# A change to a kernel

A Trainium2 kernel in raw Bass. Each change is traced through the code before it is run; then its result is given, and at the end why.

## The inputs

From the reference program:

~~~python
kernel_name = 'mk_prb_d2_jaxref_r4_2d0a06'
~~~

The reference program's inputs, by name, type and shape:

~~~text
L0_attn_seq_embeddings: float32 [8, 1024, 256]
L0_attn_in_proj_w: float32 [1024, 256]
L0_attn_conv_w: float32 [512, 1, 4]
L0_attn_conv_b: float32 [512]
L0_attn_x_proj_w: float32 [96, 512]
L0_attn_dt_proj_w: float32 [512, 64]
L0_attn_dt_proj_b: float32 [512]
L0_attn_A_log: float32 [512, 16]
L0_attn_D: float32 [512]
L0_attn_out_proj_w: float32 [256, 512]
L0_attn_ffn_w1: float32 [1024, 256]
L0_attn_ffn_b1: float32 [1024]
L0_attn_ffn_w2: float32 [256, 1024]
L0_attn_ffn_b2: float32 [256]
L0_ffn_scores: float32 [1024, 8]
L0_ffn_expert_weights: float32 [1024, 2]
L0_ffn_top_experts: int32 [1024, 2]
L0_ffn_w1: float32 [256, 2048]
L0_ffn_w2: float32 [2048, 256]
L1_attn_qkv_w: float32 [256, 768]
L1_attn_qkv_b: float32 [768]
L1_attn_w1_write: float32 [256, 64]
L1_attn_w2_write: float32 [256, 64]
L1_attn_w1_read: float32 [256, 64]
L1_attn_w2_read: float32 [256, 64]
L1_attn_memv_w: float32 [256, 256]
L1_attn_memv_b: float32 [256]
L1_attn_memg_w: float32 [256, 16]
L1_attn_memg_b: float32 [16]
L1_attn_mem_scale: float32 [16]
L1_attn_out_w: float32 [256, 256]
L1_attn_out_b: float32 [256]
L1_attn_J: float32 [6, 6]
L1_attn_decays: float32 [16]
L1_ffn_W1: float32 [1024, 256]
L1_ffn_b1: float32 [1024]
L1_ffn_W2: float32 [256, 1024]
L1_ffn_b2: float32 [256]
L1_ffn_scale: float32 []
~~~

## The kernel

This version passes the check below. Parts that the changes do not touch are left out, as marked.

~~~python
from contextlib import ExitStack
import concourse.bass as bass
from concourse import mybir
F32 = mybir.dt.float32
F32R = mybir.dt.float32r
BF16 = mybir.dt.bfloat16
ALU = mybir.AluOpType
ACT = mybir.ActivationFunctionType
AX_X = mybir.AxisListType.X
P = 128
B, S, D = 8, 1024, 256
NT = S // P
KD = D // P
HALF = 512
NC = S // HALF
TC = HALF // P
DI, NS, DTR, NCONV = 512, 16, 64, 4
MI = DI // P
FF = 1024
MF = FF // P
ME = 2048 // P
H, DH, NG = 16, 16, 8
VC = 2 * (DH + 1)
VW = 64
SLOTS = 3
VP = 32
VC1 = DH + 1
NPQ = 21
FCH = 3
FR = 7 * H
# ... lines 31 to 39 left out
    at, out = 0, {}
# ... lines 41 to 47 left out
def ring_plan(units, orders=None):
    plan, owner, turn = {}, {}, {"a": {}, "v": {}}
    for name, _, drainers in units if orders is None else ():
        for who in drainers:
# ... lines 52 to 54 left out
        for who, order in orders.items():
# ... lines 56 to 58 left out
    for n, (name, banks, drainers) in enumerate(units):
        need = {"a": 0, "v": 0}
        for bank in banks:
            for who, k in owner.get(bank, {}).items():
                need[who] = max(need[who], k)
        mine = {who: turn[who][name] for who in drainers}
        for bank in banks:
            owner[bank] = mine
        assert name not in plan
        plan[name] = (banks, n + 1, need, mine)
# ... lines 69 to 88 left out
MD = MI // ND
# ... lines 90 to 93 left out
DECAY_BANKS = (2, 3, 4, 5)
SIDE_BANKS = (6, 7)
MOE_BANKS = (2, 3, 4)
W_SLOTS = 6
# ... lines 98 to 141 left out
    at, out = 0.0, []
    for i in range(NH + 2):
        at = max(at, float(i * STEPS))
        for unit in side_units(i):
# ... lines 146 to 152 left out
def put(table, at, task, end=NH * STEPS):
# ... lines 154 to 209 left out
    for unit in prelude_units() + [u for u, _, _ in SIDE]:
# ... lines 211 to 217 left out
def max_chunks():
    return [(it, ch) for it in range(NT) for ch in range(it // TC + 1)]
def exp_chunks():
    return [(jt, ch) for ch in range(NC) for jt in range(TC * (ch + 1))]
def max_width(it, ch):
# ... lines 223 to 237 stand in the diff
        width = 2 * exp_width(jt, ch)
        if at + width > RING_COLS:
            at = 0
        need = max([n // 2 + 1 for n, (a, w, _) in enumerate(plan) if n >= len(plan) - 24 and a < at + width
                    and at < a + w], default=0)
        plan.append((at, width, need))
        at += width
    return plan
EXPS_AT = exps_plan()
# ... lines 247 to 421 stand in the diff
    ctx = ExitStack()
    with ctx:
        def sb(name, shape, dt=F32, where=ctx):
            return where.enter_context(nc.sbuf_tensor(name, shape, dt))
        def sem(name):
            return ctx.enter_context(nc.semaphore(name))
# ... lines 428 to 431 left out
        def place(at, *buffers):
# ... lines 433 to 460 left out
        xm1, delta1, du1, h0, _ = place(
            par1_at, ("xm1", [P, MI, HALF]), ("delta1", [P, MI, HALF]), ("du1", [P, MI, HALF]), ("h0", [P, MF, HALF]))
        yT, _ = place(raw_at, ("yT", [P, MI, HALF]))
        moe2, moe_h, _ = place(par1_at, ("moe2", [P, ME, D]), ("moe_h", [P, 3, HALF]))
        moe1, _ = place(par1_at + 3 * MI * HALF * 4, ("moe1", [P, KD, ME * P]))
        xm, delta, du, gate = (xm0, xm1), (delta0, delta1), (du0, du1), (gate0, gate1)
# ... lines 467 to 469 left out
        (w_l1, x_row, xn1, xT, ident_b, mask_b, ln1_stats, ln1_mv, ln1_rstd, l1_at) = place(
            arena_at, ("w_l1", [P, W_COLS - L0_COLS]), ("x_row", [P, NT, D]), ("xn1", [P, NT, D]),
            ("xT", [P, 2, KD, S + 1]), ("ident_b", [P, P], BF16), ("mask_b", [P, P], BF16),
            ("ln1_stats", [P, NT, 6]), ("ln1_mv", [P, NT, 2]), ("ln1_rstd", [P, NT]))
        assert arena_at + 4 * (W_COLS - L0_COLS) <= after_scan
        def weight(name, k=None):
            a, b = W_AT[name]
            v = w_l0[:, a:b] if b <= L0_COLS else w_l1[:, a - L0_COLS:b - L0_COLS]
# ... lines 478 to 492 stand in the diff
            ("feat_r", [P, TC, NPQ * H]), ("gsum", [FR, FCH, 1 + HALF]))
        linesT, jlines, _ = place(lines_at, ("linesT", [6 * H, HALF]), ("jlines", [P, TC, H, 6]))
        square, _ = place(lines_at, ("square", [P, TC, 2 * H, 6]))
        prod = xn1[0:FR, 0:FCH * HALF // D, :].rearrange("p a d -> p (a d)").rearrange("p (c n) -> p c n", c=FCH)
        g1, g2, h_at = place(body_at, ("g1", [P, KD, FF]), ("g2", [P, MF, D]))
        h1, _ = place(h_at, ("h1", [P, MF, HALF]))
        zT, _ = place(h_at, ("zT", [P, KD, S]))
        ps = ctx.enter_context(nc.psum_tensor("ps", [P, 8, 512], F32))
# ... lines 501 to 562 left out
        ring_filled = sem("ring_filled")
        drained_a = sem("drained_a")
        drained_v = sem("drained_v")
        xn_done = sem("xn_done")
# ... lines 567 to 572 stand in the diff
        outer_done = sem("outer_done")
        lines_read = sem("lines_read")
        lines_sq = sem("lines_sq")
        lines_sqrt = sem("lines_sqrt")
# ... lines 577 to 599 left out
        def claim(plan, unit):
            banks, _, need, _ = plan[unit]
# ... lines 602 to 606 left out
        def full(eng, plan, unit):
            banks, ready, _, _ = plan[unit]
            eng.wait_ge(ring_filled, ready)
            return ps[:, banks[0]:banks[-1] + 1, :].rearrange("p b n -> p (b n)")
        def drained(eng, plan, unit, who):
            eng.wait_ge(drained_a if who == "a" else drained_v, plan[unit][3][who])
# ... lines 613 to 632 left out
        def wide(ap, middle):
# ... lines 634 to 648 left out
        def _(sp):
# ... lines 650 to 696 left out
            sp.wait_ge(x_kept, 16 * B)
            end_round(sp, 1, leader=True)
            plan = L1_PLAN
            sp.wait_ge(setup1_p, 1)
            for task in SP_ORDER:
# ... lines 702 to 720 stand in the diff
                        for who in "av":
                            drained(sp, plan, ("qk", n // 4, i, NC - 1), who)
# ... lines 723 to 729 stand in the diff
                            j = 2 * (n % 4) + half
                            for r, part in enumerate(order):
                                src = hi if part == "h" else lo
                                row = 64 * half + DH * r
                                sp.dma_start(dst[row:row + DH, slot, :].bitcast(F32),
                                             src[DH * j:DH * (j + 1), :].bitcast(F32)).then_inc(signal[slot], 16)
                elif kind == "maxima":
                    for who in "av":
                        drained(sp, plan, ("mt", n), who)
                    for row, part in ((48, neg_hi), (49, neg_lo)):
                        sp.dma_start(qs[row:128:64, n % SLOTS, :].bitcast(F32).rearrange("h (i t) -> h i t", i=NT),
                                     part.bitcast(F32)).then_inc(neg_in[n % SLOTS], 16)
                elif kind == "resid":
                    if n:
                        sp.wait_ge(out_left, 16 * (NT // 2) * n)
                    sp.dma_start(x_row[:, :, :], resid[n + 1].rearrange("(t p) d -> p t d", p=P)).then_inc(resid_in, 16)
# ... lines 746 to 753 left out
        def _(pe):
            mm, tp = nc.tensor.matmul, nc.tensor.transpose
# ... lines 756 to 761 left out
            def side(unit):
                kind, j = unit[0], unit[1]
                bank = claim(L0_PLAN, unit)
                half = slice((j % NC) * HALF, (j % NC + 1) * HALF)
# ... lines 766 to 946 left out
            def dense(unit):
# ... lines 948 to 967 left out
                elif kind == "pb":
                    t, w = unit[2], weight("tb", KD)
                    for k in range(KD):
                        mm(bank[:, 0:D], xT[:, b % 2, k, tokens(t)], w[:, k, 0:D], start=(k == 0), stop=(k == KD - 1),
                           skip_group_check=True)
# ... lines 973 to 999 left out
                elif kind == "zt":
                    c, k = unit[2:]
                    pe.wait_ge(z_done, NG * (b + 1))
                    for tt in range(TC):
                        last = tp(bank[:, tt * P:(tt + 1) * P], z[:, b % 2, TC * c + tt, k * P:(k + 1) * P], ident)
                elif kind == "wo":
                    w = weight("out", KD)
                    drained(pe, plan, ("zt", b, 2 * unit[2] // TC, KD - 1), "a")
                    for j in range(2):
                        t = 2 * unit[2] + j
                        for k in range(KD):
# ... lines 1011 to 1035 stand in the diff
                                  stop=(m == MF - 1))
                last.then_inc(ring_filled, 1)
            for unit in PE_ORDER:
                if unit[0] in ("sm", "mt", "st", "pv", "ot"):
                    attend(unit)
# ... lines 1041 to 1044 left out
        def _(act):
            def f(out_, in_, func, **kw):
                return nc.scalar.activation(out_, in_, func, **kw)
# ... lines 1048 to 1055 left out
            def norm_tile(b, t):
                act.wait_ge(scale_done, b + 1)
                act.wait_ge(offset_done, b + 1)
                f(x_row0[:, t, :], x_row0[:, t, :], ACT.Identity, scale=ln_rstd[:, t:t + 1],
                  bias=ln_shift[:, t:t + 1]).then_inc(norm_done, 1)
# ... lines 1061 to 1149 left out
            banks = len(DECAY_BANKS)
            for k in range(NH * STEPS):
# ... lines 1152 to 1163 left out
                f(state_bank(k), delta[j % 2][:, e * MD + d, :], ACT.Exp,
                  scale=neg_a[:, (e * MD + d) * NS + n:(e * MD + d) * NS + n + 1]).then_inc(decay_done, 1)
# ... lines 1166 to 1172 left out
            for task in ACT_ORDER:
                kind, n = task[0], task[1]
                if kind == "st":
                    both = full(act, plan, task).rearrange("p (i n) -> p i n", i=2)[:, :, 0:exp_width(*task[2:])]
                    at, width, used = EXPS_AT[EXP_AT[task[1:]]]
                    if used:
                        act.wait_ge(pt_read, used)
                    f(exps[:, at:at + width].rearrange("p (i n) -> p i n", i=2), both, ACT.Exp,
                      scale=float(DH) ** -0.5).then_inc(drained_a, 1)
                elif kind == "mt":
                    bank = full(act, plan, task)
                    if n:
                        act.wait_ge(neg_in[(n - 1) % SLOTS], 32 * ((n - 1) // SLOTS + 1))
                    f(neg_hi, bank[0:2 * NT, 0:P], ACT.Copy, scale=-1.0).then_inc(drained_a, 1)
                elif kind == "turn":
                    ch = task[2]
                    act.wait_ge(pt_read, UNITS // 2 * n + (TC // 2 if ch == 0 else UNITS // 2))
                    if n and ch == 0:
                        full(act, plan, ("ot", n - 1))
                    f(oT[:, ch * HALF:(ch + 1) * HALF], ps[:, PV_BANK, :], ACT.Copy).then_inc(oT_done, 1)
# ... lines 1193 to 1198 stand in the diff
                elif kind == "qk":
                    i, c = task[2:]
                    bank = full(act, plan, task)
                    for g in range(4 * n - SLOTS, 4 * n) if n and i + c == 0 else ():
                        act.wait_ge(q_in[g % SLOTS], loads(g, True))
                        act.wait_ge(k_in[g % SLOTS], loads(g, False))
                    col = 2 * i + n % 2
                    f((q_hi, k_hi)[i][:, c * HALF:(c + 1) * HALF], bank, ACT.Identity,
                      bias=param("qkb")[:, col:col + 1]).then_inc(drained_a, 1)
# ... lines 1208 to 1242 left out
        def _(dve):
# ... lines 1244 to 1371 left out
            scale, rate = param("scale"), param("decay")[0:FR, :]
            by_head = "p (h d) -> p h d"
            def attend(e):
                kind, g = e[0], e[1]
                h = 2 * (g % NG)
                if kind == "sm":
                    it, ch = e[2:]
# ... lines 1379 to 1399 left out
            for task in DVE_ORDER:
# ... lines 1401 to 1403 left out
                elif kind == "stats":
                    dve.wait_ge(x_loaded, 16 * (b + 1))
                    for t in (2 * task[2], 2 * task[2] + 1):
                        V.bn_stats(ln1_stats[:, t, :], xn1[:, t, :]).then_inc(stats_seen, 1)
                elif kind == "spread":
# ... lines 1409 to 1412 left out
                    V.tensor_scalar(ln1_rstd[:, :], ln1_mv[:, :, 1], EPS, None, ALU.add).then_inc(ln_var, 1)
                elif kind == "inverse":
                    dve.wait_ge(ln_sqrt, b + 1)
                    link("v", V.reciprocal(ln1_rstd[:, :], ln1_rstd[:, :]))
                elif kind == "normal":
# ... lines 1418 to 1423 stand in the diff
                    drained(dve, plan, task, "a")
                    V.scalar_tensor_tensor((q_lo, k_lo)[i][:, half], bank, param("qkb")[:, col:col + 1],
                                           (q_hi, k_hi)[i][:, half].bitcast(F32), ALU.add, ALU.subtract)\
                        .then_inc(drained_v, 1)
                elif kind == "pa":
# ... lines 1429 to 1432 left out
                    V.tensor_tensor(into[:, :, 0:DH], bank[:, 0:D].rearrange(by_head, h=H),
                                    param("vb").rearrange(by_head, h=H), ALU.add).then_inc(vals_done, 1)
                    V.tensor_tensor(gate_in[:, t, :], bank[:, 448:464], param("mgb"), ALU.add).then_inc(drained_v, 1)
# ... lines 1436 to 1464 left out
                elif kind == "fw":
# ... lines 1466 to 1470 left out
                        V.tensor_copy(gsum[:, ch, 0:1], gsum[:, ch, HALF:HALF + 1]).then_inc(gsum_set, 1)
                    dve.wait_ge(gsum_set, (b * NC + c) * FCH + ch + 1)
                    V.tensor_tensor_scan(gsum[:, ch, 1:], rate.broadcast_to([FR, HALF]), bank[0:FR, :],
                                         gsum[:, ch, 0:1], ALU.mult, ALU.add).then_inc(drained_v, 1)
                elif kind == "fr":
# ... lines 1476 to 1482 stand in the diff
                        .then_inc(drained_v, 1)
                elif kind == "ms":
                    tiles = slice(TC * task[2], TC * (task[2] + 1))
                    V.tensor_tensor(mem_in[:, tiles, :],
                                    full(dve, plan, task)[:, 0:TC * H].rearrange("p (t h) -> p t h", t=TC),
                                    wide(param("mscale"), TC), ALU.mult).then_inc(drained_v, 1)
                elif kind == "gate":
                    c = task[2]
                    tiles = slice(TC * c, TC * (c + 1))
                    dve.wait_ge(sig_done, NC * b + c + 1)
                    link("v", V.tensor_scalar(mem_in[:, tiles, :], mem_in[:, tiles, :], 1.0, None, ALU.add))
                    link("v", V.scalar_tensor_tensor(mem_in[:, tiles, :], gate_in[:, tiles, :], 1.0, mem_in[:, tiles, :],
                                                     ALU.add, ALU.mult))
                    link("v", V.reciprocal(mem_in[:, tiles, :], mem_in[:, tiles, :]))
                    link("v", V.tensor_reduce(gate8[:, tiles], mem_in[:, tiles, :], AX_X, ALU.add))
                    link("v", V.tensor_scalar(gate8[:, tiles], gate8[:, tiles], 1.0 / H, None, ALU.mult))
                    for t in range(TC * c, TC * (c + 1)):
# ... lines 1500 to 1513 stand in the diff
                elif kind == "o":
                    t = TC * task[2] + task[3]
                    bank = full(dve, plan, task)
                    dve.wait_ge(biased, b + 1)
                    V.tensor_tensor(x_row[:, t, :], bank[:, 0:D], x_row[:, t, :], ALU.add).then_inc(drained_v, 1)
                elif kind == "wo":
# ... lines 1520 to 1523 left out
                    V.tensor_tensor(both, bank.rearrange("p (t d) -> p t d", t=2), both, ALU.add).then_inc(drained_v, 1)
            end_round(dve, 2)
        @block.gpsimd
        def _(pool):
            G = nc.gpsimd
            def row_task(task):
                kind, j, i = task
                if kind == "du":
# ... lines 1532 to 1535 left out
                    pair = slice(i * MD, (i + 1) * MD)
# ... lines 1537 to 1573 left out
            for task in POOL_ORDER:
                kind, n = task[0], task[1]
                if kind == "select":
                    jt, ch = task[2:]
                    width = exp_width(jt, ch)
# ... lines 1579 to 1685 left out
    resid = nc.dram_tensor("resid", (B + 1, S, D), F32, kind="Internal").ap()
# ... lines 1687 to 1689 left out
~~~

## The check

Each version is built for the chip and then run in the instruction-level simulator with its race detector on. The run must end, and the outputs must be finite and agree with the reference within bounds. A version can fail by a data race, a semaphore race, a deadlock, NaN or inf, wrong values, a read of memory that it has not written, or a refusal by the build. The simulator fills memory that was never written with NaN and refuses most reads of bytes that still belong to an earlier tile.

## Change 1, to the kernel above

~~~diff
--- before.py
+++ after.py
@@ -223,15 +223,11 @@
     return min(HALF, (it + 1) * P - ch * HALF)
 def exp_width(jt, ch):
     return min(HALF, (ch + 1) * HALF - jt * P)
-MAX_LEAD = 16
-PV_LAG = 2
 UNITS = len(exp_chunks())
 ROW = NG * UNITS
 PAIRS = B * NG
 RING_COLS = 4 * S + HALF
 EXPS = [(g, jt, ch) for g in range(PAIRS) for jt, ch in exp_chunks()]
-PE_SHARE = 1.4
-TICK = 2.5
 def exps_plan():
     plan, at = [], 0
     for _, jt, ch in EXPS:
@@ -247,175 +243,213 @@
 EXP_AT = {e: n for n, e in enumerate(EXPS)}
 def last_exp(g):
     return ("st", g, NT - 1, NC - 1)
-def attention_times():
-    out = []
-    for g in range(PAIRS):
-        for k, (it, ch) in enumerate(max_chunks()):
-            out.append((g * UNITS + k - MAX_LEAD, ("sm", g, it, ch)))
-        out.append((g * UNITS + UNITS - 1 - MAX_LEAD + 2.25, ("mt", g)))
-        for k, (jt, ch) in enumerate(exp_chunks()):
-            u = g * UNITS + k
-            out.append((u + 0.5, ("st", g, jt, ch)))
-            if jt % 2:
-                out.append((u + PV_LAG + 0.75, ("pv", g, jt, ch)))
-        out.append((g * UNITS + UNITS - 1 + PV_LAG + 3.1, ("ot", g)))
-    return out
-def dense_units():
-    out = []
-    def add(name, cost, floor, *after):
-        out.append((name, cost, floor, after))
-    for b in range(B + 1):
-        first = b * ROW
-        if b:
-            for c in range(NC):
-                for k in range(KD):
-                    add(("zt", b - 1, c, k), 0.44, first + 8.0, *((("ms", b, NC - 1), 0),) if b < B else ())
-            for i in range(NT // 2):
-                add(("wo", b - 1, i), 1.72, first + 8.0, (("zt", b - 1, NC - 1, KD - 1), 0.9))
-        if b == B:
-            break
+WIDE_BANKS = ([4, 5], [6, 7])
+DENSE_BANKS = ([0], [1], [3])
+PV_BANK = 2
+SCORES = {P: 0.26, 2 * P: 0.32, 3 * P: 0.37, HALF: 0.43}
+LENGTH = {"xt": 0.55, "qk": 1.8, "pa": 1.6, "pb": 1.35, "lt": 0.5, "jw": 0.6, "fw": 0.5, "fr": 0.5, "ms": 2.2,
+          "zt": 0.55, "wo": 1.8, "e1": 0.35, "e2": 0.7, "f1": 1.85, "o": 3.55}
+EMPTY_A = {"xt": 0.61, "qk": 0.69, "pa": 0.55, "pb": 0.24, "lt": 0.6, "jw": 0.49, "zt": 0.6, "f1": 0.69, "mt": 0.27}
+EMPTY_V = {"qk": 0.75, "pa": 0.6, "pb": 0.43, "fw": 1.42, "fr": 0.75, "ms": 0.22, "e1": 0.75, "e2": 0.75, "o": 0.42,
+           "wo": 0.68, "mt": 0.28, "ot": 1.1}
+LEAD = 16
+LAG = 3
+SPANS = {"early": (-40, -26), "late": (-28, 4), "second": (12, 20), "mlp": (16, 90), "close": (8, 16)}
+def layer1_tasks():
+    tasks, before, place = {}, {}, {}
+    def add(engine, unit, length, tick, *after, late=0.06):
+        kind = (engine, unit[0])
+        tasks[(engine,) + unit] = (length, tick, [a for a in after + (before.get(kind),) if a], late)
+        before[kind] = (engine,) + unit
+    def spread(units, first, span):
+        total, at = sum(LENGTH[u[0]] for u in units), 0.0
+        for u in units:
+            place[u] = first + span[0] + (span[1] - span[0]) * at / total
+            at += LENGTH[u[0]]
+    def dense(unit, *after, a=(), v=()):
+        kind = unit[0]
+        add("p", unit, LENGTH[kind], place[unit], *after)
+        if kind in EMPTY_A:
+            add("a", unit, EMPTY_A[kind], place[unit], ("p",) + unit, *a)
+        if kind in EMPTY_V:
+            add("v", unit, EMPTY_V[kind], place[unit], (("a" if kind == "qk" else "p"),) + unit, *v)
+    def tiles(*kind):
+        return [kind + (c, k) for c in range(NC) for k in range(KD)]
+    def project(n):
         for i in range(2):
             for c in range(NC):
-                add(("qk", 2 * b + 1, i, c), 1.72, first + 13.5)
-        for k in range(KD):
-            for c in range(NC):
-                add(("e1", b, k, c), 0.86, first + 14.0, (("ms", b, NC - 1), 2.5))
-        for m in range(MF):
-            add(("f1", b, 0, m), 1.72, first + 16.0, (("e1", b, KD - 1, NC - 1), 0.9))
-        for q in range(MF // 2):
-            add(("e2", b, q), 0.86, first + 16.0, (("e1", b, KD - 1, NC - 1), 0))
-        for c in range(NC):
-            if c:
-                for m in range(MF):
-                    add(("f1", b, c, m), 1.72, first + 16.0, (("o", b, c - 1, TC - 1), 0))
-            for tt in range(TC):
-                add(("o", b, c, tt), 3.44, first + 16.0, (("f1", b, c, MF - 1), 3.6), (("e2", b, MF // 2 - 1), 0.9))
-    return [unit for b in range(B) for unit in before_row(b)] + out
-def before_row(b):
-    first, out = b * ROW, []
-    for c in range(NC):
-        for k in range(KD):
-            out.append((("xt", b, c, k), 0.44, first - 36.0, ()))
-    for i in range(2):
-        for c in range(NC):
-            out.append((("qk", 2 * b, i, c), 1.72, first - 31.0, ((("xt", b, c, KD - 1), 0.8),)))
-    for c in range(NC):
-        last = ("pb", b, TC * (c + 1) - 1)
-        out.append((("lt", b, c), 0.44, first - 30.0, ((last, 3.6),)))
-        out.append((("jw", b, c), 0.5, first - 30.0, ((("lt", b, c), 0.8),)))
-        for ch in range(FCH):
-            out.append((("fw", b, c, ch), 0.3, first - 30.0, ((("jw", b, c), 3.8),)))
-            out.append((("fr", b, c, ch), 0.3, first - 30.0, ((("jw", b, c), 3.8),)))
-        out.append((("ms", b, c), 2.7, first - 30.0, ((("fr", b, c, FCH - 1), 1.6),)))
-    for c in range(NC):
-        for t in range(TC * c, TC * (c + 1)):
-            after = ((("xt", b, NC - 1, KD - 1), 0.8),) + (((("o", b - 1, NC - 1, TC - 1), 0),) if b else ())
-            out.append((("pa", b, t), 1.56, first - 28.0, after))
-            out.append((("pb", b, t), 1.08, first - 28.0, after))
-    return out
-def dense_times():
-    left, done, now = dense_units(), {}, -40.0
-    while left:
-        best, soonest = None, None
-        for unit in left:
-            name, cost, floor, after = unit
-            if any(one not in done for one, _ in after):
-                continue
-            ready = max([floor] + [done[one][1] + lag for one, lag in after])
-            if ready <= now:
-                best = unit
-                break
-            if soonest is None or ready < soonest:
-                soonest = ready
-        if best is None:
-            now = soonest
-            continue
-        left.remove(best)
-        done[best[0]] = (now, now + best[1] / TICK)
-        now += best[1] / PE_SHARE
-    return done
-DENSE = dense_times()
-DENSE_DRAINS = {"xt": "a", "qk": "av", "pa": "av", "pb": "av", "lt": "a", "jw": "a", "fw": "v", "fr": "v", "ms": "v",
-                "zt": "a", "wo": "v", "e1": "v", "e2": "v", "f1": "a", "o": "v"}
-def ends(*name):
-    return DENSE[name][1]
-def engine_orders():
-    pe, act, dve, pool, sp = [], [], [], [], []
-    for at, unit in attention_times():
-        kind = unit[0]
-        pe.append((at, unit))
-        if kind == "sm":
-            dve.append((at + 0.35, unit))
-        elif kind == "mt":
-            act.append((at + 0.3, unit))
-            dve.append((at + 0.6, unit))
-            sp.append((at + 0.9, ("maxima", unit[1])))
-        elif kind == "st":
-            act.append((at + 0.35, unit))
-            if unit[2] // TC == unit[3]:
-                pool.append((at + 0.8, ("select",) + unit[1:]))
-        elif kind == "pv":
-            if unit[2] == TC * (unit[3] + 1) - 1:
-                act.append((at + 0.9, ("turn", unit[1], unit[3])))
-        elif kind == "ot":
-            dve.append((at + 0.4, unit))
-            pool.append((max(at + 1.2, ends("ms", unit[1] // NG, NC - 1) + 2.4), ("join", unit[1])))
-    for g in range(PAIRS):
-        sp.append((g * UNITS - 23.0, ("stack", g)))
-    for unit, (at, end) in DENSE.items():
-        pe.append((at, unit))
-        who = DENSE_DRAINS[unit[0]]
-        if "a" in who:
-            act.append((end + 0.3, unit))
-        if "v" in who:
-            dve.append((end + (0.8 if "a" in who else 0.4), unit))
+                a = [("s", "stack", g) for g in range(max(0, 4 * n - SLOTS), 4 * n)] if i + c == 0 else []
+                dense(("qk", n, i, c), ("a", "xt", n // 2, c, KD - 1), a=a)
+        for g in range(4 * n, 4 * n + 4):
+            add("s", ("stack", g), 8.8, g * UNITS - LEAD - 8, ("v", "qk", n, 1, NC - 1),
+                ("p",) + last_exp(g - SLOTS) if g >= SLOTS else None, late=2.6)
+    def pair(g):
+        b, first = g // NG, g * UNITS
+        for n, (it, ch) in enumerate(max_chunks()):
+            unit, width = ("sm", g, it, ch), max_width(it, ch)
+            add("p", unit, SCORES[width] + (0.2 if it // TC == ch else 0), first + n - LEAD,
+                ("s", "stack", g) if n == 0 else None)
+            add("v", unit, 0.18 + width / 492, first + n - LEAD, ("p",) + unit)
+        place["mt", g] = first + UNITS - LEAD
+        add("p", ("mt", g), 0.27, place["mt", g], ("v", "sm", g, NT - 1, NC - 1))
+        add("a", ("mt", g), EMPTY_A["mt"], place["mt", g], ("p", "mt", g), ("s", "maxima", g - 1) if g else None)
+        add("v", ("mt", g), EMPTY_V["mt"], place["mt", g], ("a", "mt", g))
+        add("s", ("maxima", g), 1.2, place["mt", g], ("v", "mt", g), late=2.0)
+        for n, (jt, ch) in enumerate(exp_chunks()):
+            unit, width, tick, lag = ("st", g, jt, ch), exp_width(jt, ch), first + n, first + n + LAG
+            used = EXPS_AT[EXP_AT[unit[1:]]][2]
+            add("p", unit, SCORES[width], tick, ("s", "maxima", g))
+            add("a", unit, 0.17 + width / 602, tick, ("p",) + unit, ("p", "pv") + EXPS[2 * used - 1] if used else None)
+            last = ("a",) + unit
+            if jt // TC == ch:
+                last = ("g", "select") + unit[1:]
+                add("g", ("select",) + unit[1:], 0.41, tick, ("a",) + unit)
+            if jt % 2:
+                turned = ("a", "turn") + ((g, 0) if ch else (g - 1, NC - 1))
+                add("p", ("pv",) + unit[1:], 0.08 + (exp_width(jt - 1, ch) + width) / 1180, lag, ("a",) + unit, last,
+                    ("v", "pa", b, jt), turned if jt == 1 and g + ch else None)
+            if jt == TC * (ch + 1) - 1:
+                add("a", ("turn", g, ch), 0.6, lag, ("p", "pv") + unit[1:], ("p", "ot", g - 1) if g and not ch else None)
+        add("p", ("ot", g), 0.9, first + UNITS + LAG, ("a", "turn", g, NC - 1))
+        add("v", ("ot", g), EMPTY_V["ot"], first + UNITS + LAG, ("p", "ot", g), ("g", "join", g - 1) if g else None)
+        add("g", ("join", g), 1.35, first + UNITS + LAG, ("v", "ot", g), ("v", "gate", b, NC - 1))
     for b in range(B):
         first = b * ROW
-        sp.append((first - 62.0, ("fetch", b)))
+        spread(tiles("xt", b) + [("qk", 2 * b, i, c) for i in range(2) for c in range(NC)], first, SPANS["early"])
+        spread([u for c in range(NC) for u in
+                [(kind, b, t) for t in range(TC * c, TC * (c + 1)) for kind in ("pa", "pb")] + [("lt", b, c), ("jw", b, c)]
+                + [(kind, b, c, ch) for ch in range(FCH) for kind in ("fw", "fr")] + [("ms", b, c)]],
+               first, SPANS["late"])
+        spread([("qk", 2 * b + 1, i, c) for i in range(2) for c in range(NC)], first, SPANS["second"])
+        spread([(kind, b, r) for kind in ("e1", "e2") for r in range(4)]
+               + [u for c in range(NC) for u in [("f1", b, c, m) for m in range(MF)] + [("o", b, c, t) for t in range(TC)]],
+               first, SPANS["mlp"])
+        spread(tiles("zt", b) + [("wo", b, i) for i in range(NT // 2)], first + ROW, SPANS["close"])
+    for b in range(B):
+        start = place["xt", b, 0, 0]
+        add("s", ("fetch", b), 0.6, start - 20, ("p", "ms", b - 1, NC - 1) if b else None, late=6.0)
         for i in range(NT // 2):
-            dve.append((first - 53.0 + i, ("stats", b, i)))
-            dve.append((first - 47.0 + i, ("normal", b, i)))
-        dve.append((first - 49.0, ("spread", b)))
-        act.append((first - 48.6, ("deviation", b)))
-        dve.append((first - 48.2, ("inverse", b)))
-        sp.append((first - 42.0, ("rows", b)))
-        for t in range(NT):
-            end = ends("pb", b, t)
-            pool.append((end + 0.8, ("outer", b, t)))
-            dve.append((end + 1.5, ("lines", b, t)))
+            add("v", ("stats", b, i), 0.9, start - 18, ("s", "fetch", b))
+        add("v", ("spread", b), 1.5, start - 14, ("v", "stats", b, NT // 2 - 1))
+        add("a", ("deviation", b), 2.8, start - 13, ("v", "spread", b))
+        add("v", ("inverse", b), 0.25, start - 12, ("a", "deviation", b))
+        for i in range(NT // 2):
+            add("v", ("normal", b, i), 0.9, start - 11, ("v", "inverse", b))
+        add("a", ("split", b), 0.33, start - 10, ("v", "normal", b, 0), ("s", "rows", b - 1, 1) if b else None)
+        add("v", ("split", b), 0.33, start - 9, ("a", "split", b))
+        for i in range(2):
+            add("s", ("rows", b, i), 3.8, start - 8, ("v", "split", b), ("p", "e2", b - 1, 3) if b else None,
+                late=3.0)
+        for c, k in [u[2:] for u in tiles("xt", b)]:
+            dense(("xt", b, c, k), ("v", "normal", b, 2 * c + 1), ("p", "f1", b - 2, NC - 1, MF - 1) if b > 1 else None)
+        project(2 * b)
+        project(2 * b + 1)
         for c in range(NC):
-            end = ends("pb", b, TC * (c + 1) - 1)
-            dve.append((end + 1.7, ("square", b, c)))
-            act.append((end + 2.1, ("length", b, c)))
-            dve.append((end + 2.5, ("unit", b, c)))
-            pool.append((end + 3.2, ("feat_r", b, c)))
-            pool.append((ends("jw", b, c) + 0.8, ("feat_w", b, c)))
-            end = ends("ms", b, c)
-            act.append((end + 0.8, ("logistic", b, c)))
-            dve.append((end + 1.2, ("gate", b, c)))
-            act.append((ends("f1", b, c, MF - 1) + 0.7, ("gelu", b, c)))
+            for t in range(TC * c, TC * (c + 1)):
+                n = NT * b + t
+                dense(("pa", b, t), ("a", "xt", b, NC - 1, KD - 1), ("p", "o", b - 1, NC - 1, TC - 1) if b else None,
+                      ("v", "gate", b - 1, NC - 1) if b else None, ("p", "zt", b - 2, NC - 1, KD - 1) if b > 1 else None,
+                      a=[("g", "outer", (n - TC) // NT, (n - TC) % NT)] if n >= TC else [])
+                dense(("pb", b, t), ("p", "pa", b, t))
+                add("g", ("outer", b, t), 1.1, place["pb", b, t], ("a", "pb", b, t),
+                    ("v", "lines", (n - 2) // NT, (n - 2) % NT) if n >= 2 else None)
+                add("v", ("lines", b, t), 1.1, place["pb", b, t], ("g", "outer", b, t))
+            at, n = place["lt", b, c], NC * b + c - 1
+            add("v", ("square", b, c), 1.92, at, ("v", "lines", b, TC * c + TC - 1),
+                ("g", "feat_w", n // NC, n % NC) if n >= 0 else None)
+            add("a", ("length", b, c), 2.9, at, ("v", "square", b, c))
+            add("v", ("unit", b, c), 2.65, at, ("a", "length", b, c))
+            dense(("lt", b, c), ("v", "unit", b, c))
+            dense(("jw", b, c), ("a", "lt", b, c))
+            free = ("p", "fr", b, c - 1, FCH - 1) if c else None
+            add("g", ("feat_r", b, c), 4.4, at, ("v", "unit", b, c), free)
+            add("g", ("feat_w", b, c), 4.4, at, ("a", "jw", b, c), free)
+            for ch in range(FCH):
+                dense(("fw", b, c, ch), ("g", "feat_w", b, c))
+                dense(("fr", b, c, ch), ("g", "feat_r", b, c), ("p", "fw", b, c, ch),
+                      v=[("v", "fw", b, c, ch), ("v", "split", b)] + ([("p", "ms", b, c - 1)] if c else []))
+            dense(("ms", b, c), ("v", "fr", b, c, FCH - 1))
+            add("a", ("logistic", b, c), 0.5, place["ms", b, c], ("v", "ms", b, c))
+            add("v", ("gate", b, c), 2.9, place["ms", b, c], ("a", "logistic", b, c), ("v", "pb", b, TC * c + TC - 1))
+        for kind in ("e1", "e2"):
+            for r in range(4):
+                dense((kind, b, r), ("s", "rows", b, 1), ("p", "ms", b, NC - 1))
+        at = place["e1", b, 0]
+        add("s", ("resid", b), 0.6, at - 10, ("s", "store", b - 1, NT // 2 - 1) if b else None, late=5.0)
+        add("v", ("bias", b), 2.3, at, ("s", "resid", b))
+        for c in range(NC):
+            for m in range(MF):
+                dense(("f1", b, c, m), ("v", "e1", b, 3), ("p", "o", b, 0, TC - 1) if c else
+                      ("p", "wo", b - 1, NT // 2 - 1) if b else None)
+            add("a", ("gelu", b, c), 6.2, place["o", b, c, 0] - 1, ("a", "f1", b, c, MF - 1))
+            for t in range(TC):
+                dense(("o", b, c, t), ("a", "gelu", b, c), ("v", "e2", b, 3), v=[("v", "bias", b)])
+        for c, k in [u[2:] for u in tiles("zt", b)]:
+            dense(("zt", b, c, k), ("g", "join", NG * b + NG - 1), ("p", "o", b, NC - 1, TC - 1),
+                  ("p", "ms", b + 1, NC - 1) if b + 1 < B else None)
         for i in range(NT // 2):
-            sp.append((ends("wo", b, i) + 1.0, ("store", b, i)))
-        loaded = ends("wo", b - 1, NT // 2 - 1) + 1.5 if b else -12.0
-        sp.append((loaded, ("resid", b)))
-        dve.append((loaded + 3.0, ("bias", b)))
-        assert loaded + 3.0 < ends("o", b, 0, 0)
-    return [[unit for _, unit in sorted(one, key=lambda x: x[0])] for one in (pe, act, dve, pool, sp)]
-PE_ORDER, ACT_ORDER, DVE_ORDER, POOL_ORDER, SP_ORDER = engine_orders()
-WIDE_BANKS = [[4, 5], [6, 7]]
-DENSE_BANKS = (0, 1, 3)
-PV_BANK = 2
+            dense(("wo", b, i), ("a", "zt", b, i // 2, KD - 1), v=[("v", "o", b, i // 2, i % 2 * 2 + 1)])
+            add("s", ("store", b, i), 0.6, place["wo", b, i], ("v", "wo", b, i), late=3.0)
+    for g in range(PAIRS):
+        pair(g)
+    return tasks
+def layer1_orders():
+    tasks = layer1_tasks()
+    pools = {"wide": [[0.0, banks] for banks in WIDE_BANKS], "dense": [[0.0, banks] for banks in DENSE_BANKS]}
+    missing, followers, ready, empties, needs = {}, {name: [] for name in tasks}, {}, {}, {}
+    for name in tasks:
+        if name[0] == "p" and name[1] != "pv":
+            empties[name[1:]] = [who for who in "av" if (who,) + name[1:] in tasks]
+            mine = [name] + [(who,) + name[1:] for who in "av"]
+            needs[name] = {a for who in empties[name[1:]] for a in tasks[(who,) + name[1:]][2] if a not in mine}
+            needs[name] -= set(tasks[name][2])
+    for name, (_, _, after, _) in tasks.items():
+        all_of = set(after) | needs.get(name, set())
+        missing[name], ready[name] = len(all_of), 0.0
+        for a in all_of:
+            followers[a].append(name)
+    open_tasks = {e: {n for n in tasks if n[0] == e and not missing[n]} for e in "pavgs"}
+    free, orders, banks, held = {e: 0.0 for e in "pavgs"}, {e: [] for e in "pavgs"}, {}, {}
+    for _ in tasks:
+        best = None
+        for e in "pavgs":
+            for name in open_tasks[e]:
+                start = max(ready[name], free[e])
+                if name in needs:
+                    start = max(start, min(at for at, _ in pools["wide" if name[1] in ("sm", "st", "ot") else "dense"]))
+                choice = (start, tasks[name][1], name)
+                if best is None or choice[:2] < best[:2]:
+                    best = choice
+        start, _, name = best
+        length, _, _, late = tasks[name]
+        end, e, unit = start + length, name[0], name[1:]
+        open_tasks[e].discard(name)
+        free[e] = end
+        orders[e].append(unit)
+        if name in needs:
+            held[unit] = min(pools["wide" if unit[0] in ("sm", "st", "ot") else "dense"], key=lambda pool: pool[0])
+            held[unit][0] = float("inf")
+            banks[unit] = held[unit][1]
+        elif e in "av" and unit in held:
+            empties[unit].remove(e)
+            if not empties[unit]:
+                held.pop(unit)[0] = end + 0.06
+        for one in followers[name]:
+            felt = end + (late if one[0] != e or e == "s" else 0.0)
+            ready[one] = max(ready[one], felt - (tasks[one][0] if name in needs.get(one, ()) else 0.0))
+            missing[one] -= 1
+            if not missing[one]:
+                open_tasks[one[0]].add(one)
+    return orders, banks, max(free.values())
+L1_ORDERS, L1_BANKS, L1_END = layer1_orders()
+PE_ORDER, ACT_ORDER, DVE_ORDER, POOL_ORDER, SP_ORDER = [L1_ORDERS[e] for e in "pavgs"]
 def layer1_units():
-    who = {"sm": "v", "st": "a", "ot": "v", "mt": "av"}
-    out, wide, dense = [], 0, 0
+    out = []
     for unit in PE_ORDER:
-        if unit[0] in ("sm", "st", "ot"):
-            out.append((unit, WIDE_BANKS[wide % len(WIDE_BANKS)], who[unit[0]]))
-            wide += 1
-        elif unit[0] != "pv":
-            out.append((unit, [DENSE_BANKS[dense % len(DENSE_BANKS)]], who.get(unit[0]) or DENSE_DRAINS[unit[0]]))
-            dense += 1
+        if unit in L1_BANKS:
+            out.append((unit, L1_BANKS[unit], "".join(who for who, order in (("a", ACT_SET), ("v", DVE_SET)) if unit in order)))
     return out
+ACT_SET, DVE_SET = set(ACT_ORDER), set(DVE_ORDER)
 L0_PLAN = ring_plan(layer0_units())
 L1_PLAN = ring_plan(layer1_units(), {"a": ACT_ORDER, "v": DVE_ORDER})
 def build(nc, x_in, w_in, p_in, moe1_in, moe2_in, resid, out):
@@ -478,15 +512,14 @@
             return v if k is None else v.rearrange("p (k n) -> p k n", k=k)
         (vals, z, rows, rden, total, smax, smax2, gate_in, mem_in, gate8, qs, ks, q_hi, q_lo, k_hi, k_lo, exps, oT,
          body_at) = place(
-            l1_at, ("vals", [P, 2, NT * H * VC1 + VP - VC1]), ("z", [P, 2, NT, D]), ("rows", [P, S + 2 * D], F32R),
+            l1_at, ("vals", [P, 2, NT * H * VC1 + VP - VC1]), ("z", [P, 2, NT, D]), ("rows", [P, 5, D], F32R),
             ("rden", [P, NT, 2]), ("total", [P, NT, 2, VC1]), ("smax", [P, H, NT]),
             ("smax2", [P, 2, NT - TC, NC]), ("gate_in", [P, NT, H]), ("mem_in", [P, NT, H]), ("gate8", [P, NT]),
             ("qs", [P, SLOTS, S], F32R), ("ks", [P, SLOTS, S], F32R), ("q_hi", [P, S], F32R), ("q_lo", [P, S], F32R),
             ("k_hi", [P, S], F32R), ("k_lo", [P, S], F32R), ("exps", [P, RING_COLS]), ("oT", [P, S]))
-        even, odd, odd_hi = (rows[0:8, 0:S].bitcast(F32), rows[0:8, S:S + D].bitcast(F32),
-                             rows[0:8, S + D:].bitcast(F32))
-        neg_hi, neg_lo = rows[32:32 + 2 * NT, 0:P], rows[32:32 + 2 * NT, P:2 * P]
-        zero_rows = rows[64:66, 0:S]
+        split_hi, split_lo = rows[0:2 * NT + 2, 0, :], rows[96:98 + 2 * NT, 0, :]
+        neg_hi, neg_lo = rows[32:32 + 2 * NT, 0, 0:P], rows[32:32 + 2 * NT, 0, P:]
+        zero_rows = rows[80:82, 0, :]
         pt1, pt2, outer, lines, norm, feat_w, feat_r, gsum, lines_at = place(
             body_at, ("pt1", [P, TC, 2 * 4 * H]), ("pt2", [P, TC, 2 * 4 * H]), ("outer", [P, 2, 2 * H, 4, 4]),
             ("lines", [P, 2, TC, 2 * H, 6]), ("norm", [P, TC * 2 * H]), ("feat_w", [P, TC, NPQ * H]),
@@ -567,6 +600,7 @@
         ln_var = sem("ln_var")
         ln_sqrt = sem("ln_sqrt")
         resid_in = sem("resid_in")
+        split_done = sem("split_done")
         h_read = sem("h_read")
         acc_read = sem("acc_read")
         rows_in = sem("rows_in")
@@ -702,19 +736,21 @@
                 kind, n = task[0], task[1]
                 if kind == "fetch":
                     if n:
-                        sp.wait_ge(rows_in, 160 * n)
+                        sp.wait_ge(split_done, 2 * n)
                         full(sp, plan, ("ms", n - 1, NC - 1))
                     sp.dma_start(xn1[:, :, :], resid[n + 1].rearrange("(t p) d -> p t d", p=P)).then_inc(x_loaded, 16)
                 elif kind == "rows":
-                    sp.wait_ge(xn_done, NT * n + 1)
+                    sp.wait_ge(split_done, 2 * (n + 1))
                     if n:
-                        full(sp, plan, ("e2", n - 1, MF // 2 - 1))
-                        full(sp, plan, ("e1", n - 1, KD - 1, NC - 1))
-                    for r in range(8):
-                        sp.dma_start(even[r:r + 1, (r % 4) * D:(r % 4 + 1) * D], xn1[1 + 2 * r:2 + 2 * r, 0, :])\
+                        full(sp, plan, ("e2", n - 1, 3))
+                        full(sp, plan, ("e1", n - 1, 3))
+                    i = task[2]
+                    for r, part in enumerate((split_hi, split_lo, split_hi)):
+                        sp.dma_start(rows[r:128:32, 1 + i, :].bitcast(F32), part[1 + 8 * i:9 + 8 * i:2, :].bitcast(F32))\
                           .then_inc(rows_in, 16)
-                    sp.dma_start(odd, xn1[2:18:2, 0, :]).then_inc(rows_in, 16)
-                    sp.dma_start(odd_hi[4:8, :], xn1[10:18:2, 0, :]).then_inc(rows_in, 16)
+                    for r, part in enumerate((split_hi, split_hi, split_lo)):
+                        sp.dma_start(rows[r:128:32, 3 + i, :].bitcast(F32), part[2 + 8 * i:10 + 8 * i:2, :].bitcast(F32))\
+                          .then_inc(rows_in, 16)
                 elif kind == "stack":
                     slot = n % SLOTS
                     for i in range(2):
@@ -723,7 +759,8 @@
                     if n >= SLOTS:
                         full(sp, plan, last_exp(n - SLOTS))
                         for row in (48, 112):
-                            sp.dma_start(qs[row:row + 2, slot, :].bitcast(F32), zero_rows.bitcast(F32))\
+                            sp.dma_start(qs[row:row + 2, slot, :].bitcast(F32).rearrange("p (i d) -> p i d", d=D),
+                                         zero_rows.bitcast(F32).unsqueeze(1).broadcast_to([2, S // D, D]))\
                               .then_inc(q_in[slot], 16)
                     for half in range(2):
                         for hi, lo, dst, signal, order in ((q_hi, q_lo, qs, q_in, "hhl"), (k_hi, k_lo, ks, k_in, "hlh")):
@@ -1011,25 +1048,25 @@
                             last = mm(bank[:, j * D:(j + 1) * D], zT[:, k, t * P:(t + 1) * P], w[:, k, :],
                                       start=(j == 0 and k == 0), stop=(j == 1 and k == KD - 1), skip_group_check=True)
                 elif kind == "e1":
-                    k, c = unit[2:]
-                    pe.wait_ge(rows_in, 160 * (b + 1))
-                    last = mm(bank, odd[0:4, k * P:(k + 1) * P], even[0:4, c * HALF:(c + 1) * HALF],
-                              start=True, stop=True)
+                    pe.wait_ge(rows_in, 192 * (b + 1))
+                    part = slice(32 * unit[2], 32 * unit[2] + 3)
+                    for k in range(KD):
+                        last = mm(bank[:, k * D:(k + 1) * D], rows[part, 3, k * P:(k + 1) * P], rows[part, 1, :],
+                                  start=True, stop=True, skip_group_check=True)
                 elif kind == "e2":
-                    q = unit[2]
-                    by_c = even.rearrange("e (r i c) -> e c r i", r=4, c=4)
-                    for j in range(2):
-                        last = mm(bank[:, j * D:(j + 1) * D].rearrange("p (r i) -> p r i", r=4),
-                                  odd_hi[:, j * P:(j + 1) * P], by_c[:, q], start=True, stop=True)
+                    part = slice(32 * unit[2], 32 * unit[2] + 3)
+                    for m in range(MF):
+                        last = mm(bank[:, m * 64:(m + 1) * 64], rows[part, 4, m % 2 * P:(m % 2 + 1) * P],
+                                  rows[part, 2, m // 2::4], start=True, stop=True, skip_group_check=True)
                 elif kind == "f1":
                     c, m = unit[2:]
-                    drained(pe, plan, ("e1", b, KD - 1, NC - 1), "v")
+                    drained(pe, plan, ("e1", b, 3), "v")
                     for k in range(KD):
                         last = mm(bank, g1[:, k, m * P:(m + 1) * P], xT[:, b % 2, k, tokens(TC * c, HALF)],
                                   start=(k == 0), stop=(k == KD - 1))
                 elif kind == "o":
                     c, tt = unit[2:]
-                    drained(pe, plan, ("e2", b, MF // 2 - 1), "v")
+                    drained(pe, plan, ("e2", b, 3), "v")
                     pe.wait_ge(gelu1_done, NC * b + c + 1)
                     for m in range(MF):
                         last = mm(bank[:, 0:D], h1[:, m, tt * P:(tt + 1) * P], g2[:, m, :], start=(m == 0),
@@ -1193,6 +1230,11 @@
                 elif kind == "deviation":
                     act.wait_ge(ln_var, n + 1)
                     f(ln1_rstd[:, :], ln1_rstd[:, :], ACT.Sqrt).then_inc(ln_sqrt, 1)
+                elif kind == "split":
+                    act.wait_ge(xn_done, NT * n + 1)
+                    if n:
+                        act.wait_ge(rows_in, 192 * n)
+                    f(split_hi, xn1[0:2 * NT + 2, 0, :], ACT.Copy).then_inc(split_done, 1)
                 elif kind == "xt":
                     c, k = task[2:]
                     f(xT[:, n % 2, k, tokens(TC * c, HALF)], full(act, plan, task), ACT.Copy).then_inc(drained_a, 1)
@@ -1418,6 +1460,10 @@
                     for t in (2 * task[2], 2 * task[2] + 1):
                         V.tensor_scalar(xn1[:, t, :], xn1[:, t, :], ln1_mv[:, t, 0:1], ln1_rstd[:, t:t + 1],
                                         ALU.subtract, ALU.mult).then_inc(xn_done, 1)
+                elif kind == "split":
+                    dve.wait_ge(split_done, 2 * b + 1)
+                    V.scalar_tensor_tensor(split_lo, xn1[0:2 * NT + 2, 0, :], 1.0, split_hi.bitcast(F32), ALU.mult,
+                                           ALU.subtract).then_inc(split_done, 1)
                 elif kind == "qk":
                     i, c = task[2:]
                     bank, half, col = full(dve, plan, task), slice(c * HALF, (c + 1) * HALF), 2 * i + b % 2
@@ -1476,7 +1522,6 @@
                     c, ch = task[2:]
                     bank = full(dve, plan, task)
                     drained(dve, plan, ("fw", b, c, ch), "v")
-                    dve.wait_ge(rows_in, 160 * (b + 1))
                     if c:
                         full(dve, plan, ("ms", b, c - 1))
                     V.scalar_tensor_tensor(prod[:, ch, :], gsum[:, ch, 0:HALF], rate, bank[0:FR, :], ALU.mult, ALU.mult)\
@@ -1500,14 +1545,13 @@
                         last = V.tensor_scalar(z[:, b % 2, t, :], z[:, b % 2, t, :], gate8[:, t:t + 1], None, ALU.mult)
                     last.then_inc(gates_read, 1)
                 elif kind == "e1":
-                    k, c = task[2:]
-                    half = slice(c * HALF, (c + 1) * HALF)
-                    V.scalar_tensor_tensor(g1[:, k, half], full(dve, plan, task), scale, weight("g1", KD)[:, k, half],
-                                           ALU.mult, ALU.add).then_inc(drained_v, 1)
+                    at = slice(task[2] * D, (task[2] + 1) * D)
+                    V.scalar_tensor_tensor(g1[:, :, at], full(dve, plan, task).rearrange("p (k n) -> p k n", k=KD), scale,
+                                           weight("g1", KD)[:, :, at], ALU.mult, ALU.add).then_inc(drained_v, 1)
                 elif kind == "e2":
-                    q = slice(2 * task[2], 2 * task[2] + 2)
-                    V.scalar_tensor_tensor(g2[:, q, :], full(dve, plan, task).rearrange("p (k n) -> p k n", k=2), scale,
-                                           weight("g2", MF)[:, q, :], ALU.mult, ALU.add).then_inc(drained_v, 1)
+                    at = slice(task[2] * D // 4, (task[2] + 1) * D // 4)
+                    V.scalar_tensor_tensor(g2[:, :, at], full(dve, plan, task).rearrange("p (m n) -> p m n", m=MF), scale,
+                                           weight("g2", MF)[:, :, at], ALU.mult, ALU.add).then_inc(drained_v, 1)
                 elif kind == "bias":
                     dve.wait_ge(resid_in, 16 * (b + 1))
                     V.tensor_tensor(x_row[:, :, :], x_row[:, :, :], wide(param("outb"), NT), ALU.add).then_inc(biased, 1)
~~~

### Trace

1. The diff in order.
 - The schedule constants and the functions `attention_times`, `dense_units` and `dense_times` go. `layer1_tasks` and `layer1_orders` produce five engine orders and a bank per unit.
 - `layer1_units` takes banks from `L1_BANKS`.
 - `rows` becomes [P, 5, D] F32R, with new views `split_hi`, `split_lo`, `neg_hi`, `neg_lo`, `zero_rows`.
 - A semaphore `split_done` is added.
 - SP `fetch` and `rows` change their waits, and `rows` also its DMAs. `stack` broadcasts zeros.
 - PE `e1`/`e2` become K=3 matmuls at partitions 32r. `f1`/`o` wait on new unit names.
 - ACT and DVE gain `split`. DVE `fr` loses its `rows_in` wait. DVE `e1`/`e2` slice differently.

2. Layout of `rows`. Slot 0 holds split_hi on partitions 0..17, neg on 32..47 (P:2P is 128 columns, same as before), zero_rows on 80..81 and split_lo on 96..113. Slots 1..4 receive DMAs on partitions r, r+32, r+64, r+96 for r=0..2. No two overlap. The tile shrinks from 1536 to 1280 words per partition, so space closes.

3. Who zeroes `zero_rows`? The fill is in lines left out. The old block-diagonal `even` needed zeros outside its written blocks, and the old `odd_hi[0:4]` was read by an eight-row matmul. The names `even`, `odd`, `odd_hi` vanish with no edit to the fill, so the fill must go through another name. A fill through `rows` would cover partitions 80..81, but the line is unseen. The DMA source is [2, 4, 256] by `broadcast_to([2, S // D, D])` and the destination is [2, 4, 256]. A source may repeat.

4. Row indices. Old: even_r = xn1 row 1+2r, odd_r = row 2+2r, r=0..7. New, i=0: `part[1:9:2]` is rows 1,3,5,7 into slot 1, and `part[2:10:2]` is 2,4,6,8 into slot 3. i=1: 9..15 into slot 2, 10..16 into slot 4. The source has 18 rows, so 16 is inside. All partition steps sit in dim 0.

5. Arithmetic. Slot 1 holds (hi, lo, hi) and slot 3 holds (hi, hi, lo). K=3 gives hi·hi + lo·hi + hi·lo, missing only lo·lo. `e1` r: bank columns k*256..k*256+255 give odd_r[kP+p]·even_r[d], and DVE adds them to g1[:, :, r*256:(r+1)*256]. Old column r*D+d matches.
 `e2` r: m in 0..7 writes 64 columns, lhsT half m%2, rhs `m // 2::4` (64 elements, last index 252+m//2, at most 255). Old g2[:, 2q+j, r*64+i] used even[r*256+4i+q]. With q=m//2 and j=m%2 it is the same. DVE slice r*64..r*64+63 has shape [P, 8, 64], matching the 512-column bank.

6. Does repeated `start=True` in one bank lose sums? Each group is a single matmul on disjoint columns. The Trainium skill's PSUM page says `first_mm` clears bits, not data, so earlier columns stay. Different row tiles of one tiling mode must not write one bank quadrant together: each r is its own unit, and `claim` waits until the former owner was drained, so its writes are complete. Start partition 96 is among the legal row positions 0/32/64/96 on the TensorE page.

7. Operands of `split`. ACT reads xn1[0:18] and writes F32R at partition 0. DVE reads two SBUF inputs, both starting at partition 0, and writes at 96 over 18 partitions. Same start quadrant for inputs, so the VectorE hazard does not apply.

8. Semaphores, b=0: ACT waits xn_done ≥ 1 and raises split_done to 1. DVE waits for 1 and raises it to 2. SP `rows` waits for 2 and issues 2 tasks × 6 DMAs × 16 = 192. PE waits 192. b=1: ACT waits rows_in ≥ 192, then 3, then 4. b=7: 15, 16, and rows_in 1536. Could ACT's increment 3 arrive before DVE's 2? It needs 192 in rows_in, which needs split_done 2. Closed.

9. Does the removed `rows_in` wait in `fr` uncover a write of `prod` over xn1? The DMAs no longer read xn1. The readers of the normalised rows are ACT split, DVE split and PE transposes. The `v=` list puts DVE split before `fr`, that split waited for ACT's increment, and `fr`'s own `drained` wait on `fw`, which DVE issues after the split, covers DVE's read. The transposes precede through pa → lt → jw → fr on PE, observed by `full`. `fetch` of b+1 waits split_done 2(b+1) and the last `ms`. Closed.

10. Slots 1..4 are reused after `full` of e2 3 and e1 3 of the former batch, and slot 0 after ACT's rows_in wait. DVE inherits that through split_done. For the first batch, ACT split follows xn_done, which follows x_loaded, which SP issued after `setup1_p`.

11. Can the new orders deadlock? `layer1_orders` is a list schedule: a task is placed after every listed dependency, and a bank is taken only when all its drainers were placed. One global order therefore satisfies every modelled wait. Waits tested:
 - `pt_read` used = n//2+1 against pv of EXPS[2*used-1], whose jt is odd because a pair has 4+8=12 units.
 - `turn` against ot g-1; qk against stacks 4n-3..4n-1; mt against maxima g-1; f1 c=1 against o of c=0.
 - `rows` also waits for e1 3, while only e2 3 is listed. PE's e1 3 depends on nothing SP does after the next `rows`, so the wait ends.

12. Aliases under the new order. g1/g2/h1 share bytes with the features. e1 follows ms b, pa b follows o b-1, zt b follows ms b+1, and f1 b follows wo b-1. xT[b%2] is rewritten after f1 of b-2. vals and z wait for zt b-2. The edges cover the pairs visible here. Some consuming waits are in lines left out.

13. Every name used as a dependency exists: normal i=2c+1 with c=1 is 3; feat_w at n=NC*b+c-1; lines two back. `followers[a]` meets no missing key. Ties in a set change only which valid order results.

14. Forecast: the arithmetic, counts and reuse close. The riskiest new access is `fr` writing over xn1 without the old wait; against ACT's split it is closed by `dve.wait_ge(split_done, 2 * b + 1)` plus the ("v", "split", b) edge. What remains open is whether the builder takes the K=3 F32R matmuls with a stride of 4 and start 96, the unseen fill, and a hidden alias under the new order. A pass is the likelier result.

Verdict before the run: it passes the check (chance of passing: 68 in 100).

### Result

The version passed the check.

## Why change 1 passed

A near version failed with a data race:

~~~text
PsumBankConflict: PSUM bank conflict (core 0): PE WRITE(ps) and the earlier PE WRITE(ps) both use PSUM bank 0, partitions 0-31, and nothing orders them: the earlier instruction is PE instruction #6907 and engine PE is only synchronized with PE instructions through #6884. PSUM collision: two Tensor Engine matmuls from different row tiles (stationary operands at SBUF partitions 0 and 32, tiling mode 32x128) write the same PSUM bank quadrant (partitions 0-127 and 0-127) without ordering. The PE array runs different row tiles of one tiling mode concurrently; on trn2 this is NRT error 1004 (PSUM_COLLISION) at 4 or more fp32 columns per matmul and silently wrong sums at 1-2 columns.
[cut]
~~~

From that version to this one (the hunks that bear on the fault; 4 others are left out):

~~~diff
--- before.py
+++ after.py
@@ -372,19 +372,17 @@
             add("a", ("logistic", b, c), 0.5, place["ms", b, c], ("v", "ms", b, c))
             add("v", ("gate", b, c), 2.9, place["ms", b, c], ("a", "logistic", b, c), ("v", "pb", b, TC * c + TC - 1))
-        for k in range(KD):
-            for c in range(NC):
-                dense(("e1", b, k, c), ("s", "rows", b, 1), ("p", "ms", b, NC - 1))
-        for q in range(MF // 2):
-            dense(("e2", b, q), ("s", "rows", b, 1), ("p", "ms", b, NC - 1))
-        at = place["e1", b, 0, 0]
+        for kind in ("e1", "e2"):
+            for r in range(4):
+                dense((kind, b, r), ("s", "rows", b, 1), ("p", "ms", b, NC - 1))
+        at = place["e1", b, 0]
         add("s", ("resid", b), 0.6, at - 10, ("s", "store", b - 1, NT // 2 - 1) if b else None, late=5.0)
         add("v", ("bias", b), 2.3, at, ("s", "resid", b))
         for c in range(NC):
             for m in range(MF):
-                dense(("f1", b, c, m), ("v", "e1", b, KD - 1, NC - 1), ("p", "o", b, 0, TC - 1) if c else
+                dense(("f1", b, c, m), ("v", "e1", b, 3), ("p", "o", b, 0, TC - 1) if c else
                       ("p", "wo", b - 1, NT // 2 - 1) if b else None)
             add("a", ("gelu", b, c), 6.2, place["o", b, c, 0] - 1, ("a", "f1", b, c, MF - 1))
             for t in range(TC):
-                dense(("o", b, c, t), ("a", "gelu", b, c), ("v", "e2", b, MF // 2 - 1), v=[("v", "bias", b)])
+                dense(("o", b, c, t), ("a", "gelu", b, c), ("v", "e2", b, 3), v=[("v", "bias", b)])
         for c, k in [u[2:] for u in tiles("zt", b)]:
             dense(("zt", b, c, k), ("g", "join", NG * b + NG - 1), ("p", "o", b, NC - 1, TC - 1),
@@ -1051,20 +1049,17 @@
                                       start=(j == 0 and k == 0), stop=(j == 1 and k == KD - 1), skip_group_check=True)
                 elif kind == "e1":
-                    k, c = unit[2:]
                     pe.wait_ge(rows_in, 192 * (b + 1))
-                    for r in range(2):
-                        part = slice(32 * (2 * c + r), 32 * (2 * c + r) + 3)
-                        last = mm(bank[:, r * D:(r + 1) * D], rows[part, 3, k * P:(k + 1) * P], rows[part, 1, :],
+                    part = slice(32 * unit[2], 32 * unit[2] + 3)
+                    for k in range(KD):
+                        last = mm(bank[:, k * D:(k + 1) * D], rows[part, 3, k * P:(k + 1) * P], rows[part, 1, :],
                                   start=True, stop=True, skip_group_check=True)
                 elif kind == "e2":
-                    q = unit[2]
-                    for j in range(2):
-                        for r in range(4):
-                            part, at = slice(32 * r, 32 * r + 3), j * D + r * D // 4
-                            last = mm(bank[:, at:at + D // 4], rows[part, 4, j * P:(j + 1) * P], rows[part, 2, q::4],
-                                      start=True, stop=True, skip_group_check=True)
+                    part = slice(32 * unit[2], 32 * unit[2] + 3)
+                    for m in range(MF):
+                        last = mm(bank[:, m * 64:(m + 1) * 64], rows[part, 4, m % 2 * P:(m % 2 + 1) * P],
+                                  rows[part, 2, m // 2::4], start=True, stop=True, skip_group_check=True)
                 elif kind == "f1":
                     c, m = unit[2:]
-                    drained(pe, plan, ("e1", b, KD - 1, NC - 1), "v")
+                    drained(pe, plan, ("e1", b, 3), "v")
                     for k in range(KD):
                         last = mm(bank, g1[:, k, m * P:(m + 1) * P], xT[:, b % 2, k, tokens(TC * c, HALF)],
@@ -1551,12 +1546,11 @@
                     last.then_inc(gates_read, 1)
                 elif kind == "e1":
-                    k, c = task[2:]
-                    half = slice(c * HALF, (c + 1) * HALF)
-                    V.scalar_tensor_tensor(g1[:, k, half], full(dve, plan, task), scale, weight("g1", KD)[:, k, half],
-                                           ALU.mult, ALU.add).then_inc(drained_v, 1)
+                    at = slice(task[2] * D, (task[2] + 1) * D)
+                    V.scalar_tensor_tensor(g1[:, :, at], full(dve, plan, task).rearrange("p (k n) -> p k n", k=KD), scale,
+                                           weight("g1", KD)[:, :, at], ALU.mult, ALU.add).then_inc(drained_v, 1)
                 elif kind == "e2":
-                    q = slice(2 * task[2], 2 * task[2] + 2)
-                    V.scalar_tensor_tensor(g2[:, q, :], full(dve, plan, task).rearrange("p (k n) -> p k n", k=2), scale,
-                                           weight("g2", MF)[:, q, :], ALU.mult, ALU.add).then_inc(drained_v, 1)
+                    at = slice(task[2] * D // 4, (task[2] + 1) * D // 4)
+                    V.scalar_tensor_tensor(g2[:, :, at], full(dve, plan, task).rearrange("p (m n) -> p m n", m=MF), scale,
+                                           weight("g2", MF)[:, :, at], ALU.mult, ALU.add).then_inc(drained_v, 1)
                 elif kind == "bias":
                     dve.wait_ge(resid_in, 16 * (b + 1))
~~~

The easiest place to break was `e1`/`e2`. Their K=3 operands now start at partitions 0, 32, 64 and 96, so each start is a different PE row tile. The TensorE write rule on the skill's PSUM page, which the message repeats, is that matmuls from different row tiles of one tiling mode must not write one bank quadrant unordered.

This version computes `part = slice(32 * unit[2], 32 * unit[2] + 3)` once per unit. Inside a unit the loop runs over `k` or `m`, so all matmuls into that bank share one row tile. A later unit takes a bank through `claim`, whose printed lines read `need` from the plan; its waits are left out. `ring_plan` fills `need` with the bank's last drains.

The near version looped `for r in range(2)` in `e1` and `for r in range(4)` in `e2`, inside one bank with no wait between matmuls. Its message names bank 0 and stationary partitions 0 and 32, likely the first two matmuls of such a unit; it does not name the unit. Disjoint columns did not help, since the rule goes by bank and quadrant.

The DVE slices follow the regrouping. For `e1`, `g1[:, :, at]` takes KD blocks of 256 columns. For `e2`, `g2[:, :, at]` takes eight blocks of 64. Each is 512 columns, matching the bank.

On a chip. No chip run of this version is shown, and a pass in the simulator leaves that open.

The trace in hindsight. Step 6 decided it: it asked about row tiles sharing a bank and closed the doubt with one `r` per unit plus the drained bank. One `r` per unit is what the near version lacked; no printed hunk changes how a bank is claimed. Its statement of what `claim` waits for rests on left-out lines.

Recounted: 2 × 6 × 16 = 192 for `rows_in`, 1536 after eight batches, 4 + 8 = 12 units per pair, and a last `e2` index of 252 + 3 = 255.

Step 3 guessed at the unseen fill of `zero_rows`, and step 12 covered only the printed aliases. The pass settles both for the check. It also settles that the build takes the K=3 F32R matmuls at start 96 with the stride of 4, and that the new orders end.

To carry over. When small-K matmuls are moved to operands at partitions 0, 32, 64 and 96, check that no PSUM bank quadrant receives unordered writes from different row tiles of one tiling mode, even if the columns are disjoint. Check also that the draining slices follow the new grouping.
